# A change to a kernel

A Trainium2 kernel in raw Bass. Each change is traced through the code before it is run; then its result is given, and at the end why.

## The inputs

The reference program's inputs, by name, type and shape:

~~~text
x: float32 [8, 256, 256]
ctx_512: float32 [8, 1601, 64]
L0_xattn_Wq: float32 [2048, 256]
L0_xattn_w_kc_q: float32 [16, 128, 192]
L0_xattn_w_kc_kv: float32 [16, 128, 64]
L0_xattn_W_qr: float32 [16, 192, 64]
L0_xattn_W_kr: float32 [16, 64, 64]
L0_xattn_Wo: float32 [256, 2048]
L0_ffn_W_r: float32 [256, 1]
L0_ffn_b_r: float32 [1]
L0_ffn_W1: float32 [256, 1024]
L0_ffn_b1: float32 [1024]
L0_ffn_W2: float32 [1024, 256]
L0_ffn_b2: float32 [256]
L0_ffn_position_ids: int32 [4, 512]
L0_ffn_cache_position: int32 [512]
L1_xattn_Wq: float32 [256, 256]
L1_xattn_Wkv_expand: float32 [512, 64]
L1_xattn_Wout: float32 [256, 256]
L1_ffn_Wg: float32 [256, 8]
L1_ffn_W1: float32 [8, 256, 352]
L1_ffn_W3: float32 [8, 256, 352]
L1_ffn_W2: float32 [8, 352, 256]
L1_ffn_sw1: float32 [256, 352]
L1_ffn_sw3: float32 [256, 352]
L1_ffn_sw2: float32 [352, 256]
~~~

## The kernel

This version passes the check below. Parts that the changes do not touch are left out, as marked.

~~~python
from contextlib import ExitStack
import numpy as np
import concourse.bass as bass
from concourse import mybir
ALU = mybir.AluOpType
ACT = mybir.ActivationFunctionType
F32 = mybir.dt.float32
F16 = mybir.dt.float16
BF16 = mybir.dt.bfloat16
U32 = mybir.dt.uint32
AX = mybir.AxisListType
P = 128
BF_NP = mybir.dt.np(BF16)
B, S, D = 8, 256, 256
L = 1601
ST = S // P
NT = B * ST
DK = D // P
H0, K0, DC, DCQ, R0 = 16, 128, 64, 192, 64
LT = -(-L // P)
# ... lines 21 to 27 stand in the diff
SHIFT_ROWS = 16
SHIFT_MUL = 1.0 / (SHIFT_ONE * SHIFT_ROWS)
LN_1024 = float(np.log(1024.0))
LIVE = []
def new_semaphore(nc, name):
    LIVE.append(nc.alloc_semaphore(name))
    return LIVE[-1]
# ... lines 35 to 46 left out
def rstd_refined(nc, link, rstd, root, agg, tmp):
# ... lines 48 to 51 left out
    link(nc.vector.tensor_scalar(tmp, tmp, -0.5, 1.5, ALU.mult, ALU.add))
    link(nc.vector.tensor_tensor(rstd, rstd, tmp, ALU.mult))
def phase_weights(nc, ctx, t, keep):
    def sb(name, shape, dt=F32):
        return ctx.enter_context(nc.sbuf_tensor(name, shape, dt))
    def sem(name):
        return new_semaphore(nc, name)
# ... lines 59 to 65 stand in the diff
    wo = sb("a_wo", [P, DK, H0 * K0])
    x = sb("a_x", [P, NT, D])
# ... lines 68 to 77 stand in the diff
    kv = keep["kv"]
    junk = sb("a_junk", [P, DK * DCQ])
# ... lines 80 to 82 left out
    w_scale = sb("a_w_scale", [P, H0])
    m_scale = sb("a_m_scale", [P, H0])
# ... lines 85 to 99 left out
    chain = sem("a_chain")
# ... lines 101 to 107 stand in the diff
                                                  sem("kv_turned"), sem("roped"))
# ... lines 109 to 115 left out
    with nc.Block() as block:
        @block.sync
        def _(sp):
# ... lines 119 to 136 left out
            sp.dma_start(wo[:], t["L0_xattn_Wo"].rearrange("(c e) k -> e c k", e=P)).then_inc(in_o, 16)
# ... lines 138 to 155 stand in the diff
                r = rot[b % 2]
                pool.wait_ge(in_k[b], 32)
                if b >= 2:
                    pool.wait_ge(roped, b - 1)
# ... lines 160 to 166 left out
                if b < POOL_SUMS:
                    nc.gpsimd.tensor_tensor(kv[:, b], kv[:, b], r[:], ALU.add).then_inc(roped, 1)
# ... lines 169 to 238 left out
        def _(act):
# ... lines 240 to 253 left out
            for g in range(H0 // 2):
                n = A_RT + g
                act.wait_ge(a_full, n + 1)
                nc.scalar.activation(rT[:, 2 * g:2 * g + 2, :].rearrange("r h c -> r (h c)"),
                                     psA[n % 4][0:R0, :], ACT.Copy).then_inc(a_done, 1)
            for g in range(H0 // 2):
                n = A_WOT + g
                act.wait_ge(a_full, n + 1)
                nc.scalar.activation(woT[:, 2 * g:2 * g + 2, :].rearrange("k h e -> k (h e)"),
                                     psA[n % 4][:, :], ACT.Copy).then_inc(a_done, 1)
            act.wait_ge(d_done, D_M + N_M)
            for h in range(H0):
                act.wait_ge(norms_ready, H0 + h)
                nc.scalar.activation(junk[0:HALF, 0:2 * DC], m[:, h, :, :].rearrange("p e d -> p (e d)"),
                                     ACT.Square,
                                     accum_out=norms[0:HALF, H0 + h:H0 + h + 1]).then_inc(norms_ready, 1)
# ... lines 270 to 278 left out
        def _(dve):
# ... lines 280 to 293 left out
            for j in range(NT):
                nc.vector.tensor_scalar(x[:, j, :], x[:, j, :], agg[:, j, 0:1], rstd[:, j:j + 1],
                                        ALU.subtract, ALU.mult).then_inc(xln_ready, 1)
            dve.wait_ge(d_full, 1)
            nc.vector.tensor_scalar(nsum[:, 0:H0], psD[0][:, 0:H0], 1e-30, None, ALU.add).then_inc(d_done, 1)
            dve.wait_ge(d_done, 1)
            dve.sem_inc(wsum_ready, 1)
            dve.wait_ge(wnorm_ready, 1)
# ... lines 302 to 317 stand in the diff
                split_rest(2 * g + 1)
# ... lines 319 to 324 stand in the diff
                nc.vector.tensor_copy(wvo[:, 2 * g:2 * g + 2, :].rearrange("p g e -> p (g e)"),
# ... lines 326 to 331 left out
            link(nc.vector.tensor_scalar(bound[:], bound[:], 4.0 * D, 1e-30, ALU.mult, ALU.add))
            dve.sem_inc(b2_ready, 1)
            dve.wait_ge(bound_ready, 1)
            link(nc.vector.reciprocal(bound[:], bound[:]))
# ... lines 336 to 346 stand in the diff
                nc.vector.tensor_tensor(keep["xl"][:, :, 256 * g:256 * (g + 1)],
                                        psD[n % 4][:].rearrange("p (c s) -> p c s", c=DK),
                                        keep["xh"][:, :, 256 * g:256 * (g + 1)], ALU.subtract).then_inc(d_done, 1)
            for b in range(B):
                if b < POOL_SUMS:
                    dve.wait_ge(roped, b + 1)
# ... lines 353 to 358 left out
def phase_context(nc, ctx, t, keep):
    def sb(name, shape, dt=F32):
        return ctx.enter_context(nc.sbuf_tensor(name, shape, dt))
    def sem(name):
        return new_semaphore(nc, name)
# ... lines 364 to 376 left out
    with nc.Block() as block:
        @block.sync
# ... lines 379 to 386 stand in the diff
        def _(pool):
# ... lines 388 to 395 left out
        def _(dve):
# ... lines 397 to 414 left out
            for b in range(B):
                link(nc.vector.tensor_scalar(V[:, b, :, DC:2 * DC], kv[:, b], kscale[:, 0:1], None, ALU.mult))
                nc.vector.scalar_tensor_tensor(out=V[:, b, :, 0:DC], in0=kv[:, b], scalar=kscale[:, 0:1],
                                               in1=V[:, b, :, DC:2 * DC], op0=ALU.mult,
                                               op1=ALU.subtract).then_inc(v_ready, 1)
# ... lines 420 to 435 left out
        def _(act):
            act.dma_start(keep["ident16"][:], t["ident16"]).then_inc(in_ident, 16)
            for n, (b, lo, hi) in enumerate(jobs):
                w = min(hi * P, L) - lo * P
                act.wait_ge(kt_full, n + 1)
                if b % 2 == 0:
                    nc.scalar.activation(KK2[DC:P, b * L + lo * P:b * L + lo * P + w], ps[n % 8][DC:P, 0:w],
                                         ACT.Copy).then_inc(k2_done, 1)
                nc.scalar.activation(KK1[:, b * L + lo * P:b * L + lo * P + w], ps[n % 8][:, 0:w],
                                     ACT.Copy).then_inc(k1_done, 1)
def phase_attention0(nc, ctx, t, keep):
    def sb(name, shape, dt=F32):
        return ctx.enter_context(nc.sbuf_tensor(name, shape, dt))
    def sem(name):
        return new_semaphore(nc, name)
    HALF_L = 400
    TAIL = L - 3 * HALF_L
    AHEAD = 4
    V, KK1, KK2, xh, xl = keep["V"], keep["KK1"], keep["KK2"], keep["xh"], keep["xl"]
    kk1 = sb("c_kk1", [P, L], F16)
    kk2 = sb("c_kk2", [P, L], F16)
    kkm = [sb(f"c_kkm{i}", [P, TAIL], F16) for i in range(2)]
# ... lines 458 to 467 stand in the diff
    rest = [sb(f"c_rest{i}", [P, 4 * S if i < 3 else S], F16) for i in range(4)]
    mcol = sb("c_mcol", [P, ST, DC], F16)
    exp_scale = [sb(f"c_exp_scale{i}", [P, 1]) for i in range(AHEAD)]
    W = 2 * DC + 1
    acc = [sb(f"c_acc{i}", [P, ST, W]) for i in range(2)]
    psS = [ctx.enter_context(nc.psum_tensor(f"c_psS{i}", [P, 1024], F32)) for i in range(2)]
    psM = ctx.enter_context(nc.psum_tensor("c_psM", [P, 2, 512], F32))
    psQ = ctx.enter_context(nc.psum_tensor("c_psQ", [P, 512], F32))
    psV = ctx.enter_context(nc.psum_tensor("c_psV", [P, 512], F32))
# ... lines 477 to 484 stand in the diff
    s_full, exp_done = sem("s_full"), sem("exp_done")
    rest_done = sem("rest_done")
# ... lines 487 to 493 stand in the diff
    N = B * H0
    GROUPS = [(0, 4), (4, 8), (8, 12), (12, 13)]
    CHUNKS = [((0, HALF_L), (HALF_L, HALF_L)), ((L - 2 * TAIL, TAIL), (L - TAIL, TAIL))]
    def head(n):
        return n % H0
    def refill_x(queue, b):
        for i, part in enumerate((xh, xl)):
            queue.dma_start(xb[:, i], part[:, :, bass.ds(b * S, S)]).then_inc(in_xb, 16)
    def refill_maxima(queue, b, half):
        for i, (c0, w) in enumerate(CHUNKS[half]):
            queue.dma_start(kkm[half][i * DC:(i + 1) * DC, 0:w],
                            KK1[DC:P, bass.ds(b * L + c0, w)]).then_inc(in_kkm[half], 16)
    def refill_scores(queue, b, g):
        c0, c1 = GROUPS[g][0] * P, min(GROUPS[g][1] * P, L)
        for part, whole in ((kk1, KK1), (kk2, KK2)):
            queue.dma_start(part[:, c0:c1], whole[:, bass.ds(b * L + c0, c1 - c0)]).then_inc(in_kk[g], 16)
# ... lines 510 to 512 left out
                     ).then_inc(in_v[g], 16)
# ... lines 514 to 533 stand in the diff
                if b is not None and u == 3:
                    sp.wait_ge(s_full, 4 * n + 2)
                    refill_scores(sp, b, 1)
                    sp.wait_ge(s_full, 4 * n + 3)
# ... lines 538 to 547 stand in the diff
                    sp.wait_ge(pv_done, 4 * n + 6)
                    refill_values(sp, b, 1)
# ... lines 550 to 557 stand in the diff
                if b is not None and u == 3:
                    sp.wait_ge(pv_done, 4 * n + 7)
                    refill_values(sp, b, 2)
                sp.wait_ge(pv_drained, n + 2)
                sp.dma_start(t["acc_scr"][n], acc[u % 2][:]).then_inc(sent[u % 2], 16)
                if b is not None and u == 3:
                    refill_values(sp, b, 3)
# ... lines 565 to 573 stand in the diff
                sp.wait_ge(sent[u], 16 + 16 * (H0 // 2))
            sp.dma_start(keep["wvo"], t["wvo_scr"]).then_inc(keep["in_wvo"], 16)
            sp.dma_start(keep["acc0"].rearrange("p h s w -> p h (s w)"),
                         t["acc_scr"][0:H0].rearrange("h p s w -> p h (s w)")).then_inc(keep["in_acc0"], 16)
# ... lines 578 to 611 stand in the diff
                if k == 0 and not (isinstance(n, int) and n == 0):
                    pe.wait_ge(shift_done, n)
                if not (isinstance(n, int) and n == 0 and k == 0):
                    pe.wait_ge(mx_done, 4 * n + k)
                for i, (c0, w) in enumerate(CHUNKS[half]):
                    rows = slice(i * DC, (i + 1) * DC)
                    mm = pe.matmul(psM[:, i, 0:w], q1[slot][rows, st * P:(st + 1) * P],
                                   kkm[half][rows, 0:w], start=True, stop=True)
                mm.then_inc(mx_full, 1)
            def shift(n):
                for st in range(ST):
                    mm = pe.transpose(shiftT[:, st, :], mcol[:, st, :], ident16[:])
                mm.then_inc(shift_full, 1)
            def scores(n, g, slot, part=None):
                lo, hi = GROUPS[g]
                k0, k1 = part or (0, 2 * (hi - lo))
# ... lines 628 to 638 left out
            def values(n, g, part=None):
# ... lines 640 to 645 left out
                high = prob[g][:].bitcast(BF16).rearrange("p (c t) -> p c t", t=2)[:, :, 1]
                for i in range(lo + t0, lo + t1):
                    r = P if i < LT - 1 else LLAST
                    for st in range(ST):
                        c0 = (i - lo) * S + st * P
                        pe.matmul(psV[:, st * W:(st + 1) * W], high[0:r, c0:c0 + P],
                                  vb[0:r, i, :],
                                  start=(i == 0 and st == 0), stop=False, skip_group_check=True)
                        mm = pe.matmul(psV[:, st * W + DC:(st + 1) * W], rest[g][0:r, c0:c0 + P],
                                       vb[0:r, i, DC:W],
                                       start=False, stop=(i == LT - 1), skip_group_check=True)
# ... lines 657 to 682 stand in the diff
                pe.wait_ge(in_v[g], 16)
            scores(0, 0, 0)
# ... lines 685 to 690 stand in the diff
                        if i == 1:
# ... lines 692 to 700 stand in the diff
                        if i == 2:
                            maxima(n + 2, 0, s2)
                        scores(n + 1, 0, s1, (2 * i, 2 * i + 2))
# ... lines 704 to 717 stand in the diff
            def exp(n, g, slot):
# ... lines 719 to 724 left out
                nc.scalar.activation(prob[g][0:r, 0:w], psS[g % 2][0:r, 0:w], ACT.Exp, bias=keep["ln1024"][0:r, :],
                                     scale=exp_scale[slot][0:r, :]).then_inc(exp_done, 1)
# ... lines 727 to 730 left out
            act.sem_inc(exp_done, 2)
# ... lines 732 to 739 stand in the diff
                    n = AHEAD * j + u
                    exp(n, 1, u)
                    exp(n, 2, u)
# ... lines 743 to 772 stand in the diff
                dve.wait_ge(in_kkm[(k + 1) % 2], 32 * ((n + (k + 1) // 4) // H0) + 32)
                w = CHUNKS[half][0][1]
                nc.vector.tensor_reduce(mxp[:, st, half:half + 1], psM[:, :, 0:w], AX.XY,
                                        ALU.max).then_inc(mx_done, 1)
            def join(n, slot):
                dve.wait_ge(mx_done, 4 * n + 4)
                nc.vector.tensor_scalar(exp_scale[slot][:], keep["qk_scale"][:, bass.ds(head(n), 1)], 1.0, None,
                                        ALU.mult).then_inc(mx_joined, 1)
                nc.vector.tensor_reduce(mx, mxp, AX.X, ALU.max).then_inc(mx_joined, 1)
                dve.wait_ge(mx_joined, 2 * n + 2)
                if not isinstance(n, int) or n > 0:
                    dve.wait_ge(shift_full, n)
                m = mx.unsqueeze(2).broadcast_to([P, ST, SHIFT_ROWS])
                nc.vector.tensor_scalar(mcol[:, :, 0:SHIFT_ROWS], m, -SHIFT_MUL, None,
                                        ALU.mult).then_inc(mcol_done, 1)
                dve.wait_ge(mcol_done, 2 * n + 1)
# ... lines 789 to 818 stand in the diff
                lo, hi = GROUPS[g]
# ... lines 820 to 822 left out
                high = prob[g][:].bitcast(BF16).rearrange("p (c t) -> p c t", t=2)[:, :, 1]
                nc.gpsimd.tensor_tensor(rest[g][0:r, 0:w], prob[g][0:r, 0:w], high[0:r, 0:w],
                                        ALU.subtract).then_inc(rest_done, 1)
# ... lines 826 to 833 left out
def phase_project0(nc, ctx, t, keep, x):
    def sb(name, shape, dt=F32):
        return ctx.enter_context(nc.sbuf_tensor(name, shape, dt))
    def sem(name):
        return new_semaphore(nc, name)
    W = 2 * DC + 1
    G = H0 // 2
    wvo = keep["wvo"]
# ... lines 842 to 943 left out
class Norm:
    POOL_TILES = 3
    def __init__(self, nc, ctx, t, x, xn, xT, tag, banks):
        def sb(name, shape, dt=F32):
            return ctx.enter_context(nc.sbuf_tensor(tag + name, shape, dt))
        def sem(name):
            return new_semaphore(nc, tag + name)
# ... lines 951 to 1019 left out
FT = DFF // P
# ... lines 1021 to 1024 left out
def phase_ffn0(nc, ctx, t, x, xn, xT):
    def sb(name, shape, dt=F32):
        return ctx.enter_context(nc.sbuf_tensor("e_" + name, shape, dt))
    def sem(name):
        return new_semaphore(nc, "e_" + name)
# ... lines 1030 to 1039 left out
    w2 = sb("w2", [P, FT, D])
    rows = sb("rows", [P, NT * P])
# ... lines 1042 to 1046 left out
    slot = sb("slot", [P, NT])
# ... lines 1048 to 1221 left out
def phase_qkv1(nc, ctx, t, x, xn, xT, qT, kT, v, vm):
    def sb(name, shape, dt=F32):
        return ctx.enter_context(nc.sbuf_tensor("f_" + name, shape, dt))
    def sem(name):
        return new_semaphore(nc, "f_" + name)
# ... lines 1227 to 1334 left out
def phase_attention1(nc, ctx, t, x, qT, kT, v, vm):
    def sb(name, shape, dt=F32):
        return ctx.enter_context(nc.sbuf_tensor("g_" + name, shape, dt))
    def sem(name):
        return new_semaphore(nc, "g_" + name)
# ... lines 1340 to 1355 left out
    psS = [ctx.enter_context(nc.psum_tensor(f"g_psS{i}", [P, 1024], F32)) for i in range(2)]
# ... lines 1357 to 1385 left out
    with nc.Block() as block:
# ... lines 1387 to 1427 left out
        def _(pe):
            def scores(b, k, u):
                js, w, st = unit(k)
                hh = k // 3
                slot = psS[k % 2]
# ... lines 1433 to 1435 left out
                j0, step = js[0], js[1] - js[0]
                for i in range(2):
                    rows = slice(i * 64, (i + 1) * 64)
# ... lines 1439 to 1568 left out
        def _(dve):
            def maxima(b, k):
                n = UNITS * b + k
                dve.wait_ge(s_full, n + 1)
                if not isinstance(n, int) or n >= 2:
                    dve.wait_ge(exp_done, n)
                nh = len(heads(k))
                nc.vector.tensor_reduce(bias[k % 2][:, 0:nh], psS[k % 2][:].rearrange("p (h k) -> p h k", h=nh),
                                        AX.X, ALU.max, negate=True).then_inc(bias_ready, 1)
# ... lines 1578 to 1595 left out
            def add(b):
                dve.wait_ge(p_full, b + 1)
                rows = x[:, bass.ds(b * ST, ST), :]
# ... lines 1599 to 1632 left out
def phase_moe(nc, ctx, t, x, xn, xT):
    def sb(name, shape, dt=F32):
        return ctx.enter_context(nc.sbuf_tensor("m_" + name, shape, dt))
    def sem(name):
        return new_semaphore(nc, "m_" + name)
    FTN = len(FT1)
# ... lines 1639 to 1649 left out
    w2 = [sb(f"w2_{i}", [P, FTN, D]) for i in range(2)]
# ... lines 1651 to 1668 left out
    slot = sb("slot", [P, NT])
# ... lines 1670 to 1673 left out
    psH = [ctx.enter_context(nc.psum_tensor(f"m_psH{i}", [P, 512], F32)) for i in range(4)]
# ... lines 1675 to 1678 left out
    zeroed, chain, const = sem("zeroed"), sem("chain"), sem("const")
# ... lines 1680 to 1685 left out
    stored = [sem(f"stored{i}") for i in range(2)]
# ... lines 1687 to 1697 left out
    with nc.Block() as block:
        @block.sync
        def _(sp):
# ... lines 1701 to 1711 left out
            def weights(e, u):
# ... lines 1713 to 1763 left out
        def _(pe):
            def hidden(n, a1, a3, moving, part):
                for f in ((0,), (1, 2))[part]:
                    f0, fw = FT1[f]
                    slot = psH[f]
# ... lines 1769 to 1799 left out
            def own(e, j, u, last):
# ... lines 1801 to 1839 left out
        def _(act):
# ... lines 1841 to 1853 left out
            def own(e, u, last=None):
# ... lines 1855 to 1879 left out
        def _(dve):
# ... lines 1881 to 1936 left out
            nc.vector.tensor_copy(s_idx[:], slot[:]).then_inc(idx_ready, 1)
# ... lines 1938 to 1947 left out
            def add_own(j0, j1):
                for j in range(j0, j1):
                    nc.vector.scalar_tensor_tensor(out=x[:, j, :], in0=back[:, j, :], scalar=gate[:, j:j + 1],
                                                   in1=x[:, j, :], op0=ALU.mult, op1=ALU.add).then_inc(x_final, 1)
# ... lines 1952 to 1959 left out
            add_shared(n, i)
# ... lines 1961 to 1968 stand in the diff
    "oe_scr": (E1 * CAP1, D),
}
def tables():
    def rope(length, dim):
        e = np.arange(0, dim, 2, dtype=np.float32) / np.float32(dim)
        inv = (np.float32(1.0) / np.power(10000.0, e.astype(np.float64)).astype(np.float32)).astype(np.float32)
        f = (np.arange(length, dtype=np.float32)[:, None] * inv[None, :]).astype(np.float64)
        return (np.repeat(np.sin(f), 2, axis=1).astype(np.float32),
                np.repeat(np.cos(f), 2, axis=1).astype(np.float32))
# ... lines 1978 to 1986 stand in the diff
        full = np.zeros((LT * P, DC), np.float32)
        full[:L] = tab
        tabs[name] = full.reshape(LT, P, DC).transpose(1, 0, 2)
    tabs["ident"] = np.eye(P, dtype=np.float32)
    tabs["upper"] = np.triu(np.ones((P, P), np.float32)).astype(BF_NP)
    tabs["iota"] = np.broadcast_to(np.arange(P, dtype=np.float32), (P, P))
# ... lines 1993 to 2001 left out
def build(nc, t):
    LIVE.clear()
    with ExitStack() as whole:
        def sb(ctx, name, shape, dt=F32):
            return ctx.enter_context(nc.sbuf_tensor(name, shape, dt))
# ... lines 2007 to 2010 left out
        wvo = kv[:, n_acc:n_acc + H0 // 2 * D].rearrange("p (g d) -> p g d", g=H0 // 2)
        layer0 = whole.enter_context(ExitStack())
        keep = {
            "qscale": sb(layer0, "qscale", [P, H0]),
            "qk_scale": sb(layer0, "qk_scale", [P, H0]),
            "k_unscale": k_unscale,
            "acc0": acc0,
# ... lines 2018 to 2024 stand in the diff
            "kv": kv.rearrange("p (b t d) -> p b t d", b=B, t=LT),
            "xh": sb(layer0, "xh", [P, DK, B * S], F16),
            "xl": sb(layer0, "xl", [P, DK, B * S], F16),
# ... lines 2028 to 2037 stand in the diff
        keep["KK2"] = sb(layer0, "KK2", [P, B * L], F16)
# ... lines 2039 to 2042 left out
        layer0.close()
# ... lines 2044 to 2083 left out
~~~

## The check

Each version is built for the chip and then run in the instruction-level simulator with its race detector on. The run must end, and the outputs must be finite and agree with the reference within bounds. A version can fail by a data race, a semaphore race, a deadlock, NaN or inf, wrong values, a read of memory that it has not written, or a refusal by the build. The simulator fills memory that was never written with NaN and refuses most reads of bytes that still belong to an earlier tile.

## Change 1, to the kernel above

~~~diff
--- before.py
+++ after.py
@@ -21,7 +21,9 @@
 LLAST = L - (LT - 1) * P
 HALF = DCQ // 2
 EPS = 1e-5
-W2_PAD = 16
+NP0 = H0 // 2
+PQ = 3 * P
+REM = HALF - (P - HALF)
 QK_TOP = 2.0 ** 14
 W_TOP = 2.0 ** 12
 SHIFT_ONE = 2.0 ** 15
@@ -59,7 +61,9 @@
     wqk = sb("a_wqk", [P, H0 * (D + DCQ)])
     wq = wqk[:, 0:H0 * D].rearrange("p (h d) -> p h d", h=H0)
     wkcq = wqk[:, H0 * D:H0 * (D + DCQ)].rearrange("p (h q) -> p h q", h=H0)
-    w2p = wqk[:, 0:H0 * DK * DCQ].bitcast(F16).rearrange("p (h t q) -> p h t q", h=H0, t=2)
+    w2p = wqk[:, 0:H0 * DK * DCQ].bitcast(F16).rearrange("p (g q) -> p g q", g=NP0)
+    wA = w2p[:, :, 0:8 * P].rearrange("p g (t a k) -> p g t a k", t=2, k=P)
+    wR = w2p[:, :, 8 * P:12 * P].rearrange("p g (t a k) -> p g t a k", t=2, k=REM)
     wqr = sb("a_wqr", [HALF, H0, 2, R0])
     wkr = sb("a_wkr", [DC, H0, R0])
     wkckv = sb("a_wkckv", [P, H0, DC])
@@ -68,10 +72,9 @@
     w2 = sb("a_w2", [P, H0, DK * DCQ])
     rT = sb("a_rT", [R0, H0, DCQ + DC])
     m = sb("a_m", [HALF, H0, 2, DC])
-    m2 = w2[0:HALF].rearrange("p h q -> p (h q)")[:, 0:H0 * 4 * DC].rearrange("p (h a b d) -> p h a b d",
-                                                                            h=H0, a=2, b=2)
     woT = sb("a_woT", [P, H0, D])
     wvo = sb("a_wvo", [P, H0 // 2, D])
+    mzero = wvo[:].rearrange("p g d -> p (g d)")[:, 0:PQ]
     rot = [sb(f"a_rot{i}", [P, LT, DC]) for i in range(2)]
     cosk = sb("a_cosk", [P, LT, DC])
     sink = sb("a_sink", [P, LT, DC])
@@ -101,7 +104,8 @@
     consts, agg_done = sem("a_consts"), sem("a_agg_done")
     var_ready, root_ready, xln_ready = sem("var_ready"), sem("root_ready"), sem("xln_ready")
     norms_ready, b2_ready, bound_ready = sem("norms_ready"), sem("b2_ready"), sem("bound_ready")
-    m2_ready, stored = sem("m2_ready"), sem("a_stored")
+    m_scaled, stored = sem("m_scaled"), sem("a_stored")
+    mzero_ready, m_cleared = sem("mzero_ready"), sem("m_cleared")
     wsum_ready, wnorm_ready, w2p_done, xh_done = (sem("wsum_ready"), sem("wnorm_ready"), sem("w2p_done"),
                                                   sem("xh_done"))
     in_t, kv_zeroed, rotated, kv_turned, roped = (sem("in_t"), sem("kv_zeroed"), sem("rotated"),
@@ -138,18 +142,30 @@
             sp.dma_start(wkckv[:], t["L0_xattn_w_kc_kv"].rearrange("h k d -> k h d")).then_inc(in_o, 16)
             for b in range(1, B):
                 load_context(b)
-            sp.wait_ge(w2p_done, 2 * H0)
-            sp.dma_start(t["w2_scr"].rearrange("h p c -> p h c"),
-                         wqk[:, 0:H0 * DK * DCQ].rearrange("p (h c) -> p h c", h=H0)).then_inc(stored, 16)
+            sp.wait_ge(mzero_ready, 1)
+            sp.dma_start(t["m_scr"].rearrange("g p c -> p g c"),
+                         mzero.unsqueeze(1).broadcast_to([P, NP0, PQ])).then_inc(m_cleared, 16)
+            sp.wait_ge(w2p_done, 3 * H0)
+            sp.dma_start(t["w2_scr"].rearrange("g p c -> p g c"),
+                         wqk[:, 0:H0 * DK * DCQ].rearrange("p (g c) -> p g c", g=NP0)).then_inc(stored, 16)
             sp.wait_ge(d_done, D_NM)
             sp.dma_start(t["wvo_scr"], wvo[:]).then_inc(stored, 16)
-            sp.wait_ge(m2_ready, 2)
-            sp.dma_start(t["m_scr"].rearrange("h p c -> p h c"),
-                         m2.rearrange("p h a b d -> p h (a b d)")).then_inc(stored, 16)
-            sp.wait_ge(stored, 48)
+            sp.wait_ge(m_cleared, 16)
+            sp.wait_ge(m_scaled, 1)
+            mp = m[:].rearrange("p (g u) e d -> p g u e d", u=2)
+            for e in range(2):
+                c0 = e * P
+                sp.dma_start(t["m_scr"][:, 0:HALF, c0:c0 + DC].rearrange("g p d -> p g d"),
+                             mp[:, :, 0, e, :]).then_inc(stored, 16)
+                sp.dma_start(t["m_scr"][:, HALF:P, c0 + DC:c0 + 2 * DC].rearrange("g p d -> p g d"),
+                             mp[0:P - HALF, :, 1, e, :]).then_inc(stored, 16)
+                sp.dma_start(t["m_scr"][:, e * REM:(e + 1) * REM, 2 * P + DC:PQ].rearrange("g p d -> p g d"),
+                             mp[P - HALF:HALF, :, 1, e, :]).then_inc(stored, 16)
+            sp.wait_ge(stored, 16 * 8)
         @block.gpsimd
         def _(pool):
             nc.gpsimd.memset(kv[:, :, LT - 1, :], 0.0).then_inc(kv_zeroed, 1)
+            nc.gpsimd.memset(mzero, 0.0).then_inc(mzero_ready, 1)
             pool.wait_ge(in_t, 32)
             h = DC // 2
             for b in range(B):
@@ -302,16 +318,22 @@
             link(nc.vector.reciprocal(w_scale[:], w_norm[:]))
             link(nc.vector.tensor_scalar(w_scale[:], w_scale[:], W_TOP, None, ALU.mult))
             dve.wait_ge(a_done, H0)
+            def pieces(h, part):
+                g, rows = h // 2, w2[:, h, :].rearrange("p (a k) -> p a k", k=HALF)
+                if h % 2 == 0:
+                    return [(wA[:, g, part, :, 0:HALF], rows)]
+                return [(wA[:, g, part, :, HALF:P], rows[:, :, 0:P - HALF]),
+                        (wR[:, g, part, :, :], rows[:, :, P - HALF:HALF])]
             def split(h):
-                nc.vector.tensor_scalar(w2p[:, h, 0, :], w2[:, h, :], w_scale[:, h:h + 1], None,
-                                        ALU.mult).then_inc(w2p_done, 1)
+                for out, rows in pieces(h, 0):
+                    nc.vector.tensor_scalar(out, rows, w_scale[:, h:h + 1], None, ALU.mult).then_inc(w2p_done, 1)
             def split_rest(h):
-                dve.wait_ge(w2p_done, H0 + h)
-                nc.vector.scalar_tensor_tensor(out=w2p[:, h, 1, :], in0=w2[:, h, :], scalar=w_scale[:, h:h + 1],
-                                               in1=w2p[:, h, 0, :], op0=ALU.mult,
-                                               op1=ALU.subtract).then_inc(w2p_done, 1)
+                for (out, rows), (high, _) in zip(pieces(h, 1), pieces(h, 0)):
+                    nc.vector.scalar_tensor_tensor(out=out, in0=rows, scalar=w_scale[:, h:h + 1], in1=high,
+                                                   op0=ALU.mult, op1=ALU.subtract).then_inc(w2p_done, 1)
             for h in range(H0):
                 split(h)
+            dve.wait_ge(w2p_done, 3 * NP0)
             for g in range(N_M):
                 n = D_M + g
                 split_rest(2 * g)
@@ -319,6 +341,7 @@
                 dve.wait_ge(d_full, n + 1)
                 nc.vector.tensor_copy(m[:, 2 * g:2 * g + 2, :, :].rearrange("p h e d -> p (h e d)"),
                                       psD[n % 4][0:HALF, 0:4 * DC]).then_inc(d_done, 1)
+            dve.wait_ge(m_cleared, 16)
             for g in range(N_VO):
                 n = D_VO + g
                 dve.wait_ge(d_full, n + 1)
@@ -336,11 +359,9 @@
             link(nc.vector.tensor_scalar(keep["qscale"][:], bound[:], QK_TOP, None, ALU.mult))
             link(nc.vector.tensor_tensor(m_scale[:], keep["qscale"][:], w_norm[:], ALU.mult))
             link(nc.vector.tensor_scalar(m_scale[:], m_scale[:], 1.0 / W_TOP, None, ALU.mult))
-            for k in range(2):
-                nc.vector.tensor_tensor(
-                    m2[:, :, :, k, :], m[:],
-                    m_scale[0:HALF, :].unsqueeze(2).unsqueeze(3).broadcast_to([HALF, H0, 2, DC]),
-                    ALU.mult).then_inc(m2_ready, 1)
+            nc.vector.tensor_tensor(
+                m[:], m[:], m_scale[0:HALF, :].unsqueeze(2).unsqueeze(3).broadcast_to([HALF, H0, 2, DC]),
+                ALU.mult).then_inc(m_scaled, 1)
             for g in range(N_XT):
                 n = D_XT + g
                 dve.wait_ge(xh_done, g + 1)
@@ -379,8 +400,9 @@
         def _(sp):
             for i, part in enumerate((keep["xh"], keep["xl"])):
                 sp.dma_start(keep["xb"][:, i], part[:, :, 0:S]).then_inc(keep["in_xb"], 16)
-            sp.dma_start(keep["w2s"][:, 0:DK * DCQ], t["w2_scr"][0]).then_inc(keep["in_w2"], 16)
-            sp.dma_start(keep["ms"][:], t["m_scr"][0].rearrange("p (a b) -> p a b", a=2)).then_inc(keep["in_m"], 16)
+            sp.dma_start(keep["w2s"][:, 0:4 * P], t["w2_scr"][0, :, 0:4 * P]).then_inc(keep["in_wA"], 16)
+            sp.dma_start(keep["w2s"][:, 4 * P:6 * P], t["w2_scr"][0, :, 4 * P:6 * P]).then_inc(keep["in_wR"], 16)
+            sp.dma_start(keep["ms"][:], t["m_scr"][0].rearrange("p (a b) -> p a b", a=3)).then_inc(keep["in_m"], 16)
             sp.dma_start(keep["tabA"][:], t["tabA"]).then_inc(keep["in_tab"], 16)
             sp.dma_start(keep["tabB"][:], t["tabB"]).then_inc(keep["in_tab"], 16)
         @block.gpsimd
@@ -458,10 +480,11 @@
     vb = sb("c_vb", [P, LT, 2 * DC + 1], F16)
     ident16 = keep["ident16"]
     tabA, tabB, w2s, ms, xb = (keep[name] for name in ("tabA", "tabB", "w2s", "ms", "xb"))
-    in_tab, in_w2, in_m, in_xb = (keep[name] for name in ("in_tab", "in_w2", "in_m", "in_xb"))
-    w2p = w2s[:].bitcast(F16)
-    ropeB = sb("c_ropeB", [HALF, 2, S])
-    roped = sb("c_roped", [HALF, 2, S])
+    in_tab, in_wA, in_wR, in_m, in_xb = (keep[name] for name in ("in_tab", "in_wA", "in_wR", "in_m", "in_xb"))
+    wA = w2s[:, 0:4 * P].bitcast(F16).rearrange("p (t c e k) -> p t c e k", t=2, c=DK, e=2)
+    wR = w2s[:, 4 * P:6 * P].bitcast(F16).rearrange("p (t c k) -> p t c k", t=2, c=DK)
+    ropeB = sb("c_ropeB", [P, 3, S])
+    roped = sb("c_roped", [P, 3, S])
     q1 = [sb(f"c_q1_{i}", [P, S], F16) for i in range(AHEAD)]
     q2 = [sb(f"c_q2_{i}", [P, S], F16) for i in range(AHEAD)]
     prob = [sb(f"c_prob{i}", [P, 4 * S if i < 3 else S]) for i in range(4)]
@@ -477,8 +500,9 @@
     mxp = psM[:, 0, HALF_L + DC + 4:HALF_L + DC + 4 + 2 * ST].rearrange("p (s h) -> p s h", s=ST)
     mx = psM[:, 0, HALF_L + DC + 4 + 2 * ST:HALF_L + DC + 4 + 3 * ST]
     shiftT = psM[0:DC, :, HALF_L:HALF_L + DC].bitcast(F16)
-    qb_full, rope_done, qk_full = sem("qb_full"), sem("rope_done"), sem("qk_full")
-    rope_added = sem("rope_added")
+    qA_full, qR_full, qk_full = sem("qA_full"), sem("qR_full"), sem("qk_full")
+    turnA, turnR = sem("turnA"), sem("turnR")
+    ropedA, ropedR = sem("ropedA"), sem("ropedR")
     qh_done, ql_done = sem("qh_done"), sem("ql_done")
     mx_full, mx_done, mx_joined, mcol_done = sem("mx_full"), sem("mx_done"), sem("mx_joined"), sem("mcol_done")
     shift_full, shift_done = sem("shift_full"), sem("shift_done")
@@ -487,7 +511,7 @@
     pv_done = sem("pv_done")
     pv_drained = sem("pv_drained")
     sent = [sem(f"sent{i}") for i in range(2)]
-    zeroed, pad_zeroed = sem("c_zeroed"), sem("pad_zeroed")
+    zeroed = sem("c_zeroed")
     in_kk = [sem(f"in_kk{g}") for g in range(4)]
     in_v = [sem(f"in_v{g}") for g in range(4)]
     in_kkm = [sem(f"in_kkm{i}") for i in range(2)]
@@ -514,20 +538,27 @@
     with nc.Block() as block:
         @block.sync
         def _(sp):
-            def load_w2(n):
-                sp.dma_start(w2s[:, 0:DK * DCQ], t["w2_scr"][head(n)]).then_inc(in_w2, 16)
-            def load_m(n):
-                sp.dma_start(ms[:], t["m_scr"][head(n)].rearrange("p (a b) -> p a b", a=2)).then_inc(in_m, 16)
+            def load_wA(p):
+                sp.dma_start(w2s[:, 0:4 * P], t["w2_scr"][p % NP0, :, 0:4 * P]).then_inc(in_wA, 16)
+            def load_wR(p):
+                sp.dma_start(w2s[:, 4 * P:6 * P], t["w2_scr"][p % NP0, :, 4 * P:6 * P]).then_inc(in_wR, 16)
+            def load_m(p):
+                sp.dma_start(ms[:], t["m_scr"][p % NP0].rearrange("p (a b) -> p a b", a=3)).then_inc(in_m, 16)
             for half in range(2):
                 refill_maxima(sp, 0, half)
-            for n in range(AHEAD - 1):
-                sp.wait_ge(qb_full, n + 1)
-                load_w2(n + 1)
-                sp.wait_ge(qk_full, n + 1)
-                load_m(n + 1)
+            for p in range(2):
+                sp.wait_ge(qA_full, p + 1)
+                load_wA(p + 1)
+                sp.wait_ge(qR_full, p + 1)
+                load_wR(p + 1)
+                sp.wait_ge(qk_full, p + 1)
+                load_m(p + 1)
             sp.sem_inc(sent[0], 16)
             sp.sem_inc(sent[1], 16)
-            def step(n, u, b=None):
+            def step(n, p, u, b=None):
+                if b is not None and u == 0:
+                    sp.wait_ge(qR_full, p)
+                    refill_x(sp, b)
                 if b is not None and u == 2:
                     sp.wait_ge(mx_full, 4 * (n + 1) + 4)
                     refill_maxima(sp, b, 1)
@@ -538,10 +569,12 @@
                     refill_scores(sp, b, 2)
                     sp.wait_ge(pv_done, 4 * n + 5)
                     refill_values(sp, b, 0)
-                sp.wait_ge(qb_full, n + 4)
-                if b is not None and u == 0:
-                    refill_x(sp, b)
-                load_w2(n + 4)
+                if u % 2 == 0:
+                    sp.wait_ge(qA_full, p + 1)
+                    load_wA(p + 1)
+                else:
+                    sp.wait_ge(qR_full, p + 1)
+                    load_wR(p + 1)
                 if b is not None and u == 3:
                     sp.wait_ge(s_full, 4 * n + 4)
                     refill_scores(sp, b, 3)
@@ -550,8 +583,9 @@
                 if b is not None and u == 2:
                     sp.wait_ge(s_full, 4 * (n + 1) + 1)
                     refill_scores(sp, b, 0)
-                sp.wait_ge(qk_full, n + 4)
-                load_m(n + 4)
+                if u % 2 == 1:
+                    sp.wait_ge(qk_full, p + 1)
+                    load_m(p + 1)
                 if b is not None and u == 1:
                     sp.wait_ge(mx_full, 4 * (n + 2) + 3)
                     refill_maxima(sp, b, 0)
@@ -565,9 +599,9 @@
             def batch_steps(b, following):
                 with sp.Fori(0, H0 // AHEAD - 1) as j:
                     for u in range(AHEAD):
-                        step(b * H0 + j * AHEAD + u, u)
+                        step(b * H0 + j * AHEAD + u, b * NP0 + j * (AHEAD // 2) + (AHEAD + u) // 2, u)
                 for u in range(AHEAD):
-                    step(b * H0 + (H0 - AHEAD + u), u, following)
+                    step(b * H0 + (H0 - AHEAD + u), b * NP0 + (H0 + u) // 2, u, following)
             with sp.Fori(0, B - 1) as b:
                 batch_steps(b, b + 1)
             for u in range(2):
@@ -578,34 +612,41 @@
             batch_steps(B - 1, 0)
             for u in range(2):
                 sp.wait_ge(sent[u], 16 + 16 * (N // 2))
-            sp.wait_ge(in_w2, 16 * (N + 4))
+            sp.wait_ge(in_wA, 16 * (N // 2 + 3))
+            sp.wait_ge(in_wR, 16 * (N // 2 + 3))
             for g in range(4):
                 sp.wait_ge(in_kk[g], 32 * (B + 1))
                 sp.wait_ge(in_v[g], 16 * (B + 1))
             for half in range(2):
                 sp.wait_ge(in_kkm[half], 32 * (B + 1))
             sp.wait_ge(in_xb, 32 * (B + 1))
-            sp.wait_ge(in_m, 16 * (N + 4))
+            sp.wait_ge(in_m, 16 * (N // 2 + 3))
         @block.tensor
         def _(pe):
-            def q_big(n, e, maxima_of=None):
-                if e == 0:
-                    pe.wait_ge(in_w2, 16 * (n + 1))
+            def q_rows(out, weights, maxima_of):
                 for c in range(DK):
-                    c0 = c * DCQ + e * HALF
                     for i, (w, x) in enumerate(((0, 0), (0, 1), (1, 0))):
                         if maxima_of is not None and c == DK - 1 and i == 2:
                             pe.wait_ge(mcol_done, 2 * maxima_of + 2)
-                        mm = pe.matmul(psQ[:, e * S:(e + 1) * S],
-                                       w2p[:, w * DK * DCQ + c0:w * DK * DCQ + c0 + P], xb[:, x, c, :],
+                        mm = pe.matmul(out, weights[:, w, c], xb[:, x, c, :],
                                        start=(c == 0 and i == 0), stop=(c == DK - 1 and i == 2))
-                if e == 1:
-                    mm.then_inc(qb_full, 1)
-            def q_lat(n):
-                pe.wait_ge(rope_added, n + 1)
-                pe.wait_ge(in_m, 16 * (n + 1))
-                for e in range(2):
-                    mm = pe.matmul(psQ[:, 0:S], ms[:, e, :], roped[:, e, :], start=(e == 0), stop=(e == 1))
+                return mm
+            def q_first(p, maxima_of=None):
+                pe.wait_ge(in_xb, 32 * (p // NP0) + 32)
+                pe.wait_ge(in_wA, 16 * (p + 1))
+                pe.wait_ge(ql_done, 2 * p)
+                pe.wait_ge(qh_done, 4 * p)
+                q_rows(psQ[:, 0:S], wA[:, :, :, 0], None)
+                q_rows(psQ[:, S:2 * S], wA[:, :, :, 1], maxima_of).then_inc(qA_full, 1)
+            def q_second(p, maxima_of=None):
+                pe.wait_ge(in_wR, 16 * (p + 1))
+                pe.wait_ge(ropedA, p + 1)
+                q_rows(psQ[:, 0:S], wR, maxima_of).then_inc(qR_full, 1)
+            def q_lat(p):
+                pe.wait_ge(ropedR, p + 1)
+                pe.wait_ge(in_m, 16 * (p + 1))
+                for e in range(3):
+                    mm = pe.matmul(psQ[:, S:2 * S], ms[:, e, :], roped[:, e, :], start=(e == 0), stop=(e == 2))
                 mm.then_inc(qk_full, 1)
             def maxima(n, k, slot):
                 st, half = divmod(k, 2)
@@ -657,26 +698,22 @@
                 if lo + t1 == hi:
                     mm.then_inc(pv_done, 1)
             pe.sem_inc(pv_done, 4)
-            pe.wait_ge(in_xb, 32)
-            pe.wait_ge(pad_zeroed, 1)
-            q_big(0, 0)
-            q_big(0, 1)
+            q_first(0)
+            q_second(0)
             q_lat(0)
-            for n in range(2):
-                pe.wait_ge(qh_done, n + 1)
-                if n == 0:
-                    for i in range(2):
-                        pe.wait_ge(in_kkm[i], 32)
-                maxima(n, 0, n)
-                pe.wait_ge(ql_done, n + 1)
-                q_big(n + 1, 0)
-                q_big(n + 1, 1)
-                for k in range(1, 4 - n):
-                    maxima(n, k, n)
-                if n == 0:
-                    pe.wait_ge(mcol_done, 2)
-                    shift(0)
-                q_lat(n + 1)
+            pe.wait_ge(qh_done, 4)
+            for i in range(2):
+                pe.wait_ge(in_kkm[i], 32)
+            maxima(0, 0, 0)
+            q_first(1)
+            for k in range(1, 4):
+                maxima(0, k, 0)
+            q_second(1)
+            pe.wait_ge(mcol_done, 2)
+            shift(0)
+            for k in range(3):
+                maxima(1, k, 1)
+            q_lat(1)
             pe.wait_ge(shift_done, 1)
             for g in range(4):
                 pe.wait_ge(in_kk[g], 32)
@@ -685,6 +722,7 @@
             with pe.Fori(0, N // AHEAD) as j:
                 for u in range(AHEAD):
                     n = AHEAD * j + u
+                    p = (AHEAD // 2) * j + (AHEAD + u) // 2
                     s1, s2 = (u + 1) % AHEAD, (u + 2) % AHEAD
                     scores(n, 1, u)
                     for i in range(4):
@@ -692,9 +730,10 @@
                             maxima(n + 1, 3, s1)
                         scores(n, 2, u, (2 * i, 2 * i + 2))
                         values(n, 0, (i, i + 1))
-                    pe.wait_ge(ql_done, n + 3)
-                    q_big(n + 3, 0)
-                    q_big(n + 3, 1, maxima_of=n + 1)
+                    if u % 2 == 0:
+                        q_first(p, maxima_of=n + 1)
+                    else:
+                        q_second(p, maxima_of=n + 1)
                     shift(n + 1)
                     scores(n, 3, u)
                     for i in range(4):
@@ -704,14 +743,21 @@
                         values(n, 1, (i, i + 1))
                     values(n, 2)
                     maxima(n + 2, 1, s2)
-                    q_lat(n + 3)
+                    if u % 2 == 1:
+                        q_lat(p)
                     values(n, 3)
                     maxima(n + 2, 2, s2)
         @block.scalar
         def _(act):
-            def q_high(n, slot):
-                act.wait_ge(qk_full, n + 1)
-                nc.scalar.activation(q1[slot][:], psQ[:, 0:S], ACT.Copy).then_inc(qh_done, 1)
+            def q_high(p, slot):
+                act.wait_ge(qk_full, p + 1)
+                for u in range(2):
+                    rows = slice(u * DC, (u + 1) * DC)
+                    nc.scalar.activation(q1[slot + u][rows, :], psQ[rows, S:2 * S], ACT.Copy).then_inc(qh_done, 1)
+                act.wait_ge(qh_done, 4 * p + 2)
+                for u in range(2):
+                    rows, other = slice(u * DC, (u + 1) * DC), slice((1 - u) * DC, (2 - u) * DC)
+                    nc.scalar.activation(q1[slot + u][other, :], q1[slot + u][rows, :], ACT.Copy).then_inc(qh_done, 1)
             def shift_copy(n, slot):
                 act.wait_ge(shift_full, n + 1)
                 nc.scalar.activation(q2[slot][0:DC, :].rearrange("p (s c) -> p s c", s=ST), shiftT, ACT.Copy).then_inc(shift_done, 1)
@@ -732,8 +778,7 @@
             act.sem_inc(pv_drained, 1)
             q_high(0, 0)
             shift_copy(0, 0)
-            q_high(1, 1)
-            q_high(2, 2)
+            q_high(1, 2)
             exp(0, 0, 0)
             with act.Fori(0, N // AHEAD) as j:
                 for u in range(AHEAD):
@@ -743,30 +788,42 @@
                     shift_copy(n + 1, (u + 1) % AHEAD)
                     exp(n, 3, u)
                     exp(n + 1, 0, (u + 1) % AHEAD)
-                    q_high(n + 3, (u + 3) % AHEAD)
+                    if u % 2 == 1:
+                        q_high((AHEAD // 2) * j + (AHEAD + u) // 2, u - 1)
                     act.wait_ge(pv_done, 4 * n + 8)
                     act.wait_ge(sent[u % 2], 16 * (2 * j + u // 2) + 16)
                     nc.scalar.activation(acc[u % 2][:].rearrange("p s w -> p (s w)"), psV[:, 0:ST * W],
                                          ACT.Copy).then_inc(pv_drained, 1)
         @block.vector
         def _(dve):
-            def rope(n):
-                dve.wait_ge(qb_full, n + 1)
-                if not isinstance(n, int) or n > 0:
-                    dve.wait_ge(qk_full, n)
+            def rope_first(p):
+                dve.wait_ge(qA_full, p + 1)
+                if not isinstance(p, int) or p > 0:
+                    dve.wait_ge(qk_full, p)
                 for e in range(2):
-                    nc.vector.tensor_tensor(ropeB[:, 1 - e, :], psQ[0:HALF, e * S:(e + 1) * S],
-                                            tabB[:, e * S:(e + 1) * S], ALU.mult).then_inc(rope_done, 1)
-                dve.wait_ge(rope_done, 3 * n + 2)
-                nc.vector.tensor_tensor(psQ[0:HALF, :], psQ[0:HALF, :], tabA[:], ALU.mult).then_inc(rope_done, 1)
-                dve.wait_ge(rope_done, 3 * n + 3)
-                nc.vector.tensor_tensor(roped[:].rearrange("p e s -> p (e s)"), psQ[0:HALF, :],
-                                        ropeB[:].rearrange("p e s -> p (e s)"), ALU.add).then_inc(rope_added, 1)
-            def q_low(n, slot):
-                dve.wait_ge(qh_done, n + 1)
-                dve.wait_ge(in_xb, 32 * ((n + 1) // H0) + 32)
-                nc.vector.tensor_tensor(q2[slot][DC:P, :], psQ[DC:P, 0:S], q1[slot][DC:P, :],
-                                        ALU.subtract).then_inc(ql_done, 1)
+                    nc.vector.tensor_tensor(ropeB[:, 1 - e, :], psQ[:, e * S:(e + 1) * S],
+                                            tabB[:, e * S:(e + 1) * S], ALU.mult).then_inc(turnA, 1)
+                dve.wait_ge(turnA, 3 * p + 2)
+                nc.vector.tensor_tensor(psQ[:], psQ[:], tabA[:, 0:2 * S], ALU.mult).then_inc(turnA, 1)
+                dve.wait_ge(turnA, 3 * p + 3)
+                nc.vector.tensor_tensor(roped[:, 0:2, :].rearrange("p e s -> p (e s)"), psQ[:],
+                                        ropeB[:, 0:2, :].rearrange("p e s -> p (e s)"), ALU.add).then_inc(ropedA, 1)
+            def rope_second(p):
+                dve.wait_ge(qR_full, p + 1)
+                for e in range(2):
+                    rows, other = slice(e * REM, (e + 1) * REM), slice((1 - e) * REM, (2 - e) * REM)
+                    nc.vector.tensor_tensor(ropeB[other, 2, :], psQ[rows, 0:S], tabB[rows, 2 * S:3 * S],
+                                            ALU.mult).then_inc(turnR, 1)
+                dve.wait_ge(turnR, 3 * p + 2)
+                nc.vector.tensor_tensor(psQ[:, 0:S], psQ[:, 0:S], tabA[:, 2 * S:3 * S], ALU.mult).then_inc(turnR, 1)
+                dve.wait_ge(turnR, 3 * p + 3)
+                nc.vector.tensor_tensor(roped[:, 2, :], psQ[:, 0:S], ropeB[:, 2, :], ALU.add).then_inc(ropedR, 1)
+            def q_low(p, slot):
+                dve.wait_ge(qh_done, 4 * p + 2)
+                for u in range(2):
+                    rows = slice(u * DC, (u + 1) * DC)
+                    nc.vector.tensor_tensor(q2[slot + u][DC:P, :], psQ[rows, S:2 * S], q1[slot + u][rows, :],
+                                            ALU.subtract).then_inc(ql_done, 1)
             def reduce_max(n, k):
                 st, half = divmod(k, 2)
                 dve.wait_ge(mx_full, 4 * n + k + 1)
@@ -789,30 +846,35 @@
                 nc.vector.scalar_tensor_tensor(out=mcol[:, :, SHIFT_ROWS:2 * SHIFT_ROWS], in0=m,
                                                scalar=-SHIFT_MUL, in1=mcol[:, :, 0:SHIFT_ROWS],
                                                op0=ALU.mult, op1=ALU.subtract).then_inc(mcol_done, 1)
-            nc.vector.memset(w2s[:, DK * DCQ:], 0.0).then_inc(pad_zeroed, 1)
             nc.vector.memset(mcol[:], 0.0).then_inc(zeroed, 1)
             dve.wait_ge(zeroed, 1)
             dve.wait_ge(in_tab, 32)
-            rope(0)
+            rope_first(0)
+            rope_second(0)
             q_low(0, 0)
-            for n in range(2):
-                reduce_max(n, 0)
-                rope(n + 1)
-                reduce_max(n, 1)
-                reduce_max(n, 2)
-                if n == 0:
-                    reduce_max(0, 3)
-                    join(0, 0)
-                q_low(n + 1, n + 1)
+            reduce_max(0, 0)
+            rope_first(1)
+            for k in range(1, 4):
+                reduce_max(0, k)
+            join(0, 0)
+            rope_second(1)
+            for k in range(3):
+                reduce_max(1, k)
+            q_low(1, 2)
             with dve.Fori(0, N // AHEAD) as j:
                 for u in range(AHEAD):
                     n = AHEAD * j + u
+                    p = (AHEAD // 2) * j + (AHEAD + u) // 2
                     reduce_max(n + 1, 3)
                     join(n + 1, (u + 1) % AHEAD)
-                    rope(n + 3)
+                    if u % 2 == 0:
+                        rope_first(p)
+                    else:
+                        rope_second(p)
                     for k in range(3):
                         reduce_max(n + 2, k)
-                    q_low(n + 3, (u + 3) % AHEAD)
+                    if u % 2 == 1:
+                        q_low(p, u - 1)
         @block.gpsimd
         def _(pool):
             def rest_of(n, g):
@@ -1961,8 +2023,8 @@
             dve.wait_ge(y_done, 2 * n + 4)
             add_own(NT - 4, NT)
 SCRATCH = {
-    "w2_scr": (H0, P, DK * DCQ),
-    "m_scr": (H0, HALF, 4 * DC),
+    "w2_scr": (NP0, P, DK * PQ),
+    "m_scr": (NP0, P, PQ),
     "wvo_scr": (P, H0 // 2, D),
     "acc_scr": (B * H0, P, ST, 2 * DC + 1),
     "xd_scr": (E1 * CAP1, D),
@@ -1978,9 +2040,12 @@
     sin_q, cos_q = rope(S, DCQ)
     sin_k, cos_k = rope(L, DC)
     sq, cq = sin_q.T, cos_q.T
+    def paired(low, high):
+        own, k = np.arange(P) % HALF, P - HALF
+        return np.concatenate([low[own], high[own], np.concatenate([low[k:], high[k:]])], axis=1)
     tabs = {
-        "tabA": np.concatenate([cq[:HALF], cq[HALF:]], axis=1),
-        "tabB": np.concatenate([sq[HALF:], -sq[:HALF]], axis=1),
+        "tabA": paired(cq[:HALF], cq[HALF:]),
+        "tabB": paired(sq[HALF:], -sq[:HALF]),
     }
     sgn = np.concatenate([-sin_k[:, :DC // 2], sin_k[:, DC // 2:]], axis=1)
     for name, tab in (("cosk", cos_k), ("sink", sgn)):
@@ -2018,7 +2083,7 @@
             "wvo": wvo,
             "in_acc0": new_semaphore(nc, "in_acc0"),
             "in_wvo": new_semaphore(nc, "in_wvo"),
-            **{name: new_semaphore(nc, name) for name in ("in_tab", "in_w2", "in_m", "in_xb")},
+            **{name: new_semaphore(nc, name) for name in ("in_tab", "in_wA", "in_wR", "in_m", "in_xb")},
             "amax": sb(layer0, "amax", [P, B]),
             "ln1024": sb(layer0, "ln1024", [P, 1]),
             "ident16": sb(layer0, "ident16_sb", [P, P], F16),
@@ -2028,10 +2093,10 @@
         }
         with ExitStack() as ctx:
             phase_weights(nc, ctx, t, keep)
-        keep["tabA"] = sb(layer0, "c_tabA", [HALF, 2 * S])
-        keep["tabB"] = sb(layer0, "c_tabB", [HALF, 2 * S])
-        keep["w2s"] = sb(layer0, "c_w2s", [P, DK * DCQ + W2_PAD])
-        keep["ms"] = sb(layer0, "c_ms", [HALF, 2, P])
+        keep["tabA"] = sb(layer0, "c_tabA", [P, 3 * S])
+        keep["tabB"] = sb(layer0, "c_tabB", [P, 3 * S])
+        keep["w2s"] = sb(layer0, "c_w2s", [P, DK * PQ])
+        keep["ms"] = sb(layer0, "c_ms", [P, 3, P])
         keep["xb"] = sb(layer0, "c_xb", [P, 2, DK, S], F16)
         keep["V"] = sb(layer0, "V", [P, B, LT, 2 * DC + 1], F16)
         keep["KK1"] = sb(layer0, "KK1", [P, B * L], F16)
~~~

### Trace

1. Hunks in order.
- Constants: NP0=8, PQ=384, REM=96-32=64.
- `w2p` becomes `wA`/`wR` over `wqk`; `m2` goes; `mzero` aliases `wvo`.
- Semaphores `m_scaled`, `mzero_ready`, `m_cleared` are added.
- sync: clears `m_scr`, stores `w2_scr`, makes six `m` stores. gpsimd: memset of `mzero`.
- DVE: `pieces`, `split`, `split_rest`; wait on `m_cleared`; in-place scaling of `m`.
- Context preload: `w2s` in two DMAs, `ms` as three blocks.
- Attention: `ropeB`/`roped` [P,3,S]; semaphores qA, qR, turnA/R, ropedA/R; pair-based sync loads; `q_first`, `q_second`, `q_lat`; `q_high`; rope and `q_low`; new prologues; pad memset removed.
- Scratch shapes, tables, `keep` tensors.

2. Weight shapes. `wqk[:, 0:6144]` fp32 is 12288 F16, 1536 per pair, which is 12P. `wA` takes 1024 = 2·4·128 and `wR` 512 = 2·4·64. `rows` is 384 = 4·96. An even head fills columns 0:96 of `wA`. An odd head puts rows 0:32 into 96:128 and rows 32:96 into `wR`. Every column is written. In attention `w2s[:, 0:512]` bitcasts to 1024 as t,c,e,k, with a=(c e), so it agrees. `wR` reads k=128 as (e, 64): partitions 0:64 hold the low rope half, 64:128 the high one. The layouts match.

3. Split counts. High parts give 8·1+8·2 = 24 = `3 * NP0`; rest parts give 24 more, 48 = `3 * H0`. DVE waits for 24 before any rest reads `high`, and sync waits for 48 before the store. No early store.

4. Is the memory of `mzero` shared unsafely? Pool writes it and increments `mzero_ready`; sync waits for 1 and sends the zero-stride broadcast. The first DVE write of `wvo` follows `dve.wait_ge(m_cleared, 16)`. A DMA source may repeat by the Trainium skill's DMA page. Could that new wait deadlock behind `load_context(b)`, which precedes the clear? The body is left out. The pool guards its own use of `rot` with `pool.wait_ge(roped, b - 1)` after `in_k[b]`, which fits the pool, not the DMA, writing `r`, and `kv[:, b]` is separate for every b. The printed lines show no cycle. The sync wait on `w2p_done` comes after the clear is issued and precedes nothing that the splits need.

5. The `m_scr` contents. Zeros cover [128,384] of each pair and sync waits for `m_cleared` 16 before overwriting. Blocks 0 and 1 get the even head on rows 0:96, columns 0:64, and the odd head's rows 0:32 on rows 96:128, columns 64:128. Block 2 gets the odd head's rows 32:96 at rows e·64, columns 64:128. This equals the psQ row layout. DMAs counted on `stored`: 1+1+6 = 8, so 128 agrees.

6. In-place `m[:]` scaling: can ACT still be reading `m` in its Square pass? `bound` feeds `m_scale`, and `bound` follows the norms that those activations accumulate into; `dve.wait_ge(bound_ready, 1)` lies ahead. The linking lines are partly left out, but the printed data chain requires all norms first. The store waits for `m_scaled`.

7. Rope tables. `own` is 0..95,0..31; the third block is low[32:], high[32:]. In `rope_first`, `ropeB[1-e]` takes q_e·tabB_e as before. In `rope_second` rows 0:64 go to 64:128 and back; both inputs start on the same partitions, one in PSUM, one in SBUF. The write covers all 128 partitions of `ropeB[:, 2]`. Each turn semaphore gets 3 per pair, matching 3p+2 and 3p+3.

8. The psQ bank. `q_first(p)` waits for `ql_done` 2p and `qh_done` 4p, so both readers of the previous pair are finished. `q_second` waits for `ropedA` p+1, after every `rope_first` access. `q_lat` waits for `ropedR`. ACT waits for `qk_full`, and `q_low` waits for `qh_done` 4p+2, by which time both ACT PSUM reads are complete; ACT's remaining two copies are SBUF only. Thus the PSUM collision rule of the Trainium skill's PSUM page (two engines on one bank and quadrant) is kept. Does a later `start` damage an accumulation? Each group ends before the next begins, and that page says the clear affects bits, not data.

9. `roped` reuse: `rope_first(p)` waits for `qk_full` p, meaning `q_lat(p-1)` has read all three blocks. This also protects block 2, written later on the same queue.

10. Prologue. PE: `q_first(0)`, `q_second(0)`, `q_lat(0)`, wait `qh_done` 4, maxima(0,0), `q_first(1)`, maxima(0,1..3), `q_second(1)`, shift(0), maxima(1,0..2), `q_lat(1)`. DVE mirrors it: rope 0, `q_low(0)`, reduce(0,0), `rope_first(1)`, reduce(0,1..3), join(0), `rope_second(1)`, reduce(1,0..2), `q_low(1)`. `q_second(1)` needs `ropedA` 2, available after reduce(0,0). maxima(1,0) needs `shift_done` 1, and ACT has shift_copy(0) before `q_high(1,2)`. No cycle. Waits for 0 are trivially met.

11. Loop indices. j=0: p=2,2,3,3; a middle j=16 gives 34,34,35,35; j=31 gives 64,64,65,65. At u=1 `q_high` fills slots 0,1 with heads 4j+4,4j+5; at u=3 slots 2,3 with 4j+6,4j+7. Is `q1[1]` overwritten while head 4j+1 is scored? ACT runs `exp(n, 3, u)` first, which needs the last scores of that head. `q_low` follows through `qh_done`. For the readers: at u=0 maxima(4j+2) comes after `q_first(2j+2)` has waited for `qh_done` 8j+8 and `ql_done` 4j+4, all four copies included; u=2 waits for 8j+12 and 4j+6, covering heads 4j+4 and 4j+5.

12. Cycles in a step: join(n+1) precedes rope on DVE, while the PE waits for `mcol_done` 2(n+1)+2 inside the q group. Nothing in join needs that group; its `shift_full` n+1 came one step earlier. `q_high` at u=1 needs only `q_lat(p)`, issued in that step, and the next `q_first` waits afterwards.

13. Sync loads. Prologue loads pairs 1,2; steps load up to 66, with pair 0 preloaded: 67 = 128/2+3. Every load waits for its reader: `qA_full`, `qR_full` or `qk_full` p+1. For x, u=0 of the last group has p=8b+8, waits for `qR_full` 8b+8 (all pairs of the batch), and refills. `q_first(8b+8)` waits for 32(b+1)+32. At b=7 that is 288 = 32·9.

14. Bytes that the removed pad covered: slices now stop inside `w2s[:, 0:768]`, all loaded. Space grows by 2048+1472+512+2048 = 6080 bytes per partition; the visible attention tensors total about 178,000 against roughly 212,900.

15. Weighing: no fault follows from the printed lines. The riskiest new access is the PE's `q_first(p)` overwriting psQ after a shared pair, closed by `pe.wait_ge(ql_done, 2 * p)` and `pe.wait_ge(qh_done, 4 * p)`. Residual doubt rests with the left-out `load_context` and `scores` bodies. The forecast is a pass.

Verdict before the run: it passes the check (chance of passing: 84 in 100).

### Result

The version passed the check.

## Why change 1 passed

A near version failed with a data race:

~~~text
PsumBankConflict: PSUM bank conflict (core 0): DVE READ(c_psQ) and the earlier Activation READ(c_psQ) both use PSUM bank 6, partitions 0-31, and nothing orders them: the earlier instruction is Activation instruction #116 and engine DVE is only synchronized with Activation instructions through #115.
Prior Instruction I-2281 : ACT Activation out=[dt.float16@c_q1_0_set+16384:[[256, 64], [1, 256]]] in=[dt.float32@c_psQ_set+256:[[512, 64], [1, 256]], 0, 1, 0] func=ActivationFunctionType.Copy  update:S[qh_done]++1
[cut]
~~~

From that version to this one:

~~~diff
--- before.py
+++ after.py
@@ -752,9 +752,11 @@
             def q_high(p, slot):
                 act.wait_ge(qk_full, p + 1)
-                for r0 in (0, DC):
-                    for u in range(2):
-                        k0 = r0 if u == 0 else DC - r0
-                        nc.scalar.activation(q1[slot + u][k0:k0 + DC, :], psQ[u * DC:(u + 1) * DC, S:2 * S],
-                                             ACT.Copy).then_inc(qh_done, 1)
+                for u in range(2):
+                    rows = slice(u * DC, (u + 1) * DC)
+                    nc.scalar.activation(q1[slot + u][rows, :], psQ[rows, S:2 * S], ACT.Copy).then_inc(qh_done, 1)
+                act.wait_ge(qh_done, 4 * p + 2)
+                for u in range(2):
+                    rows, other = slice(u * DC, (u + 1) * DC), slice((1 - u) * DC, (2 - u) * DC)
+                    nc.scalar.activation(q1[slot + u][other, :], q1[slot + u][rows, :], ACT.Copy).then_inc(qh_done, 1)
             def shift_copy(n, slot):
                 act.wait_ge(shift_full, n + 1)
~~~

The easiest place to break is the `psQ` bank while two engines read the same `q_lat` result. `q_high` increments `qh_done` four times per pair, but `q_low` waits only for `4 * p + 2`. So only the first two ACT copies are known to be finished when DVE reads `psQ[rows, S:2 * S]`.

Here those two are the only ACT reads of `psQ`. The other two read `q1[slot + u][rows, :]`, which is in SBUF, after `act.wait_ge(qh_done, 4 * p + 2)`. That wait also orders them behind the copies that wrote those rows.

In the near version all four activations read `psQ[u * DC:(u + 1) * DC, S:2 * S]`. The message names the third one: `c_psQ_set+256` over 64 partitions is rows 0:64, and an output offset of 16384 (64 × 256) in `c_q1_0_set` is rows 64:128, which is `r0 = DC`, `u = 0`. DVE was synchronized through #115 and the read was #116. The DVE reader is likely the first subtraction of `q_low(0, 0)`.

The message and the Trainium skill's PSUM page give the rule: two engines on one bank and quadrant need an order, even read against read. The next `q_first` waits for `qh_done` 4p and `ql_done` 2p before it overwrites the bank.

On a chip. No chip run of this version is shown, and a pass in the simulator leaves that open.

The trace in hindsight. The forecast was right, and step 8 decided it: `q_low` starts at 4p+2, "by which time both ACT PSUM reads are complete", and the remaining copies stay in SBUF. The near version's message confirms that this is the exact boundary. Step 15 named the overwrite by `q_first(p)` as the riskiest access; it is closed as stated, but the near version broke at the concurrent reads of step 8. The recount agrees: 24 and 48 splits, 128 on `stored`, 67 loads, 288 for `in_xb`, 6080 bytes of growth. Step 4 inferred from the printed waits that the pool writes `rot` in lines left out, and step 6 relied on partly omitted `bound` lines; the pass shows that the checker found no deadlock or race there, and that the version fits the memory that step 14 estimated.

To carry over. When several increments of one semaphore cover several reads of a PSUM bank and another engine waits for only part of the count, check that every read after that count has left the bank, reads against reads included.
